# A change to a kernel

A Trainium2 kernel in Tile for eight cores. Each change is traced through the code before it is run; then its result is given, and at the end why.

## The inputs

From the reference program:

~~~python
kernel_name = 'mk_decoder_postln_d1_seqx_r4_a57417'
~~~

The reference program's inputs, by name, type and shape, before any split over the cores:

~~~text
x: bfloat16 [16, 256, 256]
ctx_1024: bfloat16 [16, 77, 256]
L0_attn_w_qkv: bfloat16 [768, 256]
L0_attn_w_out: bfloat16 [256, 256]
L0_attn_b_out: bfloat16 [256]
L0_xattn_Wq: bfloat16 [256, 256]
L0_xattn_bq: bfloat16 [256]
L0_xattn_Wk: bfloat16 [256, 256]
L0_xattn_bk: bfloat16 [256]
L0_xattn_Wv: bfloat16 [256, 256]
L0_xattn_bv: bfloat16 [256]
L0_ffn_ln1_weight: bfloat16 [256]
L0_ffn_ln1_bias: bfloat16 [256]
L0_ffn_ln2_weight: bfloat16 [256]
L0_ffn_ln2_bias: bfloat16 [256]
L0_ffn_qkv_weight: bfloat16 [384, 256]
L0_ffn_proj_weight: bfloat16 [256, 256]
L0_ffn_router_weight: bfloat16 [8, 256]
L0_ffn_moe_w1: bfloat16 [8, 256, 512]
L0_ffn_moe_w2: bfloat16 [8, 512, 256]
~~~

## The kernel

This version passes the check below.

~~~python
import numpy as np
import ml_dtypes
from concourse import mybir, bass
BF = mybir.dt.bfloat16
F32 = mybir.dt.float32
U32 = mybir.dt.uint32
AF = mybir.ActivationFunctionType
ALU = mybir.AluOpType
AX = mybir.AxisListType
EPS = 1e-5
ALL = [list(range(8))]
def input_shard_spec():
    b = ("core_a", "core_b", "hbm")
    return {"x": (b, None, None), "ctx_1024": (b, None, None)}
def _constants():
    p = np.arange(128)
    ident = np.eye(128)
    hmask = (p[:, None] // 16 == p[None, :] // 16).astype(np.float64)
    jt = np.arange(64) // 16
    kmask = np.where(p[:, None] < 64, 0.25, 1.0) * (p[:, None] // 16 % 4 == jt[None, :])
    seq = np.array([2 * (o % 8) + o // 8 for o in range(16)])
    neg = np.zeros((128, 128))
    neg[:16, :] = np.where(seq[:, None] > seq[p % 16][None, :], -1e30, 0.0)
    hot = np.zeros((128, 512))
    hot[:16, :] = np.arange(16)[:, None] == (np.arange(512)[None, :] % 16)
    cb = np.concatenate([hmask, kmask, neg, hot], 1).astype(ml_dtypes.bfloat16)
    eps = np.tile(np.array([[EPS, EPS * EPS, 1e-6, -1.0]]), (128, 1))
    iota = np.tile(np.arange(8)[None, :], (128, 1))
    cf = np.concatenate([eps, iota], 1).astype(np.float32)
    return ident.astype(ml_dtypes.bfloat16), cb, cf
def kernel(tc, ins, outs):
    nc = tc.nc
    out = outs[0]
    V, A, T, P, SP = nc.vector, nc.scalar, nc.tensor, nc.gpsimd, nc.sync
    id_np, cb_np, cf_np = _constants()
    id_d = nc.inline_tensor(id_np, name="id_tab")
    cb_d = nc.inline_tensor(cb_np, name="cb_tab")
    cf_d = nc.inline_tensor(cf_np, name="cf_tab")
    with (
        tc.sbuf_pool(name="sb", bufs=1) as sb,
        tc.sbuf_pool(name="wk", bufs=2) as wk,
        tc.psum_pool(name="ps", bufs=1) as pp,
    ):
        def psA(name, shape, dt=F32):
            return pp.tile(shape, dt, tag="A", bufs=3, name=name)
        def psH(name, shape, dt=F32):
            return pp.tile(shape, dt, tag="H", bufs=3, name=name)
        def psY(name, shape, dt=F32):
            return pp.tile(shape, dt, tag="Y", bufs=2, name=name)
        turn = [0]
        def psB(name, shape, dt=F32):
            turn[0] += 1
            return (psY if turn[0] % 5 in (2, 4) else psH)(name, shape, dt)
        t_in = sb.tile
        ident_t = t_in([128, 128], BF, name="ident")
        x_sb = t_in([128, 2, 2, 256], BF, name="x_sb")
        wkv = t_in([128, 4, 256], BF, name="wkv")
        wqq = t_in([128, 2, 256], BF, name="wqq")
        cb = t_in([128, 832], BF, name="cb")
        cf = t_in([128, 12], F32, name="cf")
        ctx = t_in([77, 2, 256], BF, name="ctx")
        wq = t_in([128, 2, 256], BF, name="wq")
        wkk = t_in([128, 2, 256], BF, name="wkk")
        wv = t_in([128, 2, 256], BF, name="wv")
        wo = t_in([128, 2, 256], BF, name="wo")
        vec = t_in([10, 128], BF, name="vec")
        brow = t_in([1, 2, 256], BF, name="brow")
        wf = t_in([128, 3, 256], BF, name="wf")
        wp = t_in([128, 2, 256], BF, name="wp")
        wr = t_in([8, 256], BF, name="wr")
        w1 = t_in([128, 8, 2, 512], BF, name="w1")
        w2 = t_in([128, 8, 4, 256], BF, name="w2")
        def rows(k):
            return ins[k].rearrange("(t p) c -> p t c", p=128)
        A.dma_start(out=ident_t[:], in_=id_d[:, :])
        SP.dma_start(out=x_sb[:, 0], in_=ins["x"][:, 0:128, :].rearrange("s p c -> p s c"))
        A.dma_start(out=wkv[:], in_=rows("L0_attn_w_qkv")[:, 2:6])
        SP.dma_start(out=x_sb[:, 1], in_=ins["x"][:, 128:256, :].rearrange("s p c -> p s c"))
        A.dma_start(out=wqq[:], in_=rows("L0_attn_w_qkv")[:, 0:2])
        SP.dma_start(out=cf[:], in_=cf_d[:, :])
        SP.dma_start(out=cb[:], in_=cb_d[:, :])
        SP.dma_start(out=wo[:], in_=rows("L0_attn_w_out"))
        SP.dma_start(out=wkk[:], in_=rows("L0_xattn_Wk"))
        SP.dma_start(out=wq[:], in_=rows("L0_xattn_Wq"))
        SP.dma_start(out=ctx[:], in_=ins["ctx_1024"].rearrange("s k c -> k s c"))
        P.dma_start(out=brow[:, 0, :], in_=ins["L0_attn_b_out"].rearrange("(o c) -> o c", o=1))
        for i, k in enumerate(["L0_xattn_bq", "L0_ffn_ln1_weight", "L0_ffn_ln1_bias", "L0_ffn_ln2_weight", "L0_ffn_ln2_bias"]):
            P.dma_start(out=vec[2 * i:2 * i + 2, :], in_=ins[k].rearrange("(t p) -> t p", p=128))
        P.dma_start(out=brow[:, 1, :], in_=ins["L0_xattn_bv"].rearrange("(o c) -> o c", o=1))
        SP.dma_start(out=wv[:], in_=rows("L0_xattn_Wv"))
        SP.dma_start(out=wf[:], in_=rows("L0_ffn_qkv_weight"))
        SP.dma_start(out=wp[:], in_=rows("L0_ffn_proj_weight"))
        SP.dma_start(out=wr[:], in_=ins["L0_ffn_router_weight"][:, :])
        for e in range(0, 8, 2):
            SP.dma_start(out=w1[:, e:e + 2], in_=ins["L0_ffn_moe_w1"][e:e + 2].rearrange("e (t p) f -> p e t f", p=128))
            SP.dma_start(out=w2[:, e:e + 2], in_=ins["L0_ffn_moe_w2"][e:e + 2].rearrange("e (t p) c -> p e t c", p=128))
        ident = ident_t[:]
        hmask = cb[:, 0:128]
        kmask = cb[:, 128:192]
        negm = cb[0:16, 192:320]
        hot = cb[0:16, 320:832]
        eps1 = cf[:, 0:1]
        eps2 = cf[:, 1:2]
        eps6 = cf[:, 2:3]
        neg1 = cf[:, 3:4]
        iota8 = cf[:, 4:12]
        A.preload_act_table_set("natural_log_exp_and_others")
        wz = t_in([128, 256], BF, name="wz")
        V.memset(wz[:], 0.5)
        onest = t_in([128, 512], BF, name="onest")
        V.memset(onest[:], 1.0)
        ones = onest[0:1, 0:128]
        mhalf = t_in([128, 8], F32, name="mhalf")
        P.memset(mhalf[:], -0.5)
        ebase = t_in([128, 8], F32, name="ebase")
        P.memset(ebase[:], float(np.e))
        identf_t = t_in([128, 128], F32, name="identf")
        P.tensor_copy(identf_t[:], ident)
        identf = identf_t[:]
        pw = psA("pw", [128, 256])
        for i in range(14):
            T.matmul(pw[:], wz[:, 0:128], wz[:], start=True, stop=True)
        nr = [t_in([128, 2, 256], BF, name=f"nr{h}") for h in range(2)]
        xr = [t_in([128, 2, 256], F32, name=f"xr{h}") for h in range(2)]
        every = [[t_in([128, 8, 256], BF, name=f"every{h}{s}") for s in range(2)] for h in range(2)]
        ev = [0]
        def evac(o, i):
            ev[0] ^= 1
            if ev[0]:
                V.tensor_copy(o, i)
            else:
                A.copy(o, i)
        with tc.collective(
            replica_groups=ALL,
            shared_outs=[t[:] for t in (*nr, *xr, *every[0], *every[1])],
            sems=9,
        ) as cc:
            xT = t_in([128, 2, 512], BF, name="xT")
            for h in range(2):
                pt = psA("pt", [128, 2, 256], BF)
                for s in range(2):
                    for kt in range(2):
                        T.transpose(pt[:, kt, s * 128:(s + 1) * 128], x_sb[:, h, s, kt * 128:(kt + 1) * 128], ident)
                evac(xT[:, :, h * 256:(h + 1) * 256], pt[:])
            wkvT = t_in([128, 2, 512], BF, name="wkvT")
            for kt in range(2):
                pt = psB("ptw", [128, 512], BF)
                for o in range(4):
                    T.transpose(pt[:, o * 128:(o + 1) * 128], wkv[:, o, kt * 128:(kt + 1) * 128], ident)
                evac(wkvT[:, kt, :], pt[:])
            wqT = t_in([128, 2, 256], BF, name="wqT")
            pt = psB("ptw", [128, 2, 256], BF)
            for kt in range(2):
                for o in range(2):
                    T.transpose(pt[:, kt, o * 128:(o + 1) * 128], wqq[:, o, kt * 128:(kt + 1) * 128], ident)
            evac(wqT[:], pt[:])
            def elu1(dst, src):
                e = wk.tile([128, 512], BF, name="elu_e", tag="elu_e")
                A.activation(e[:], src, AF.Exp, bias=neg1)
                V.scalar_tensor_tensor(dst, e[:], 1.0, src, ALU.min, ALU.max)
            k_sb = [t_in([128, 2, 256], BF, name=f"k_sb{h}") for h in range(2)]
            v_sb = [t_in([128, 2, 256], BF, name=f"v_sb{h}") for h in range(2)]
            qT = t_in([128, 2, 512], BF, name="qT")
            for h in range(2):
                pk = psB("pk", [128, 512])
                T.matmul(pk[:], ones, onest[0:1, :], start=True, stop=False, skip_group_check=True)
                for s in range(2):
                    t = (2 * h + s) * 128
                    for kt in range(2):
                        T.matmul(pk[:, s * 256:(s + 1) * 256], xT[:, kt, t:t + 128], wkvT[:, kt, 0:256], start=False, stop=kt == 1, skip_group_check=True)
                elu1(k_sb[h][:].rearrange("p s c -> p (s c)"), pk[:])
            for h in range(2):
                pvv = psA("pvv", [128, 2, 256])
                for s in range(2):
                    t = (2 * h + s) * 128
                    for kt in range(2):
                        T.matmul(pvv[:, s, :], xT[:, kt, t:t + 128], wkvT[:, kt, 256:512], start=kt == 0, stop=kt == 1)
                evac(v_sb[h][:], pvv[:])
            for h in range(2):
                pq = psB("pq", [128, 2, 256])
                T.matmul(pq[:].rearrange("p a t -> p (a t)"), ones, onest[0:1, :], start=True, stop=False, skip_group_check=True)
                for hh in range(2):
                    for kt in range(2):
                        T.matmul(pq[:, hh, :], wqT[:, kt, hh * 128:(hh + 1) * 128], xT[:, kt, h * 256:(h + 1) * 256], start=False, stop=kt == 1, skip_group_check=True)
                elu1(qT[:, h], pq[:].rearrange("p a t -> p (a t)"))
            pks = psA("pks", [128, 4, 128])
            pkv = psA("pkv", [128, 4, 128])
            for dst, rhs in ((pks, None), (pkv, v_sb)):
                for s in range(2):
                    for hh in range(2):
                        c = slice(hh * 128, (hh + 1) * 128)
                        for h in range(2):
                            r = onest[:, 0:128] if rhs is None else rhs[h][:, s, c]
                            T.matmul(dst[:, 2 * s + hh, :], k_sb[h][:, s, c], r, start=h == 0, stop=h == 1)
            ksm = t_in([128, 4, 128], BF, name="ksm")
            kvm = t_in([128, 4, 128], BF, name="kvm")
            V.tensor_tensor(ksm[:], pks[:], hmask.unsqueeze(1).to_broadcast([128, 4, 128]), ALU.mult)
            V.tensor_tensor(kvm[:], pkv[:], hmask.unsqueeze(1).to_broadcast([128, 4, 128]), ALU.mult)
            oT = t_in([128, 2, 2, 256], BF, name="oT")
            def linear(h, ps):
                pd = ps("pd", [128, 2, 2, 128])
                pn = ps("pn", [128, 2, 2, 128])
                for i, (dst, m) in enumerate(((pd, ksm), (pn, kvm))):
                    for hh in range(2):
                        for s in range(2):
                            t = (2 * hh + s) * 128
                            T.matmul(dst[:, hh, s, :], m[:, 2 * s + hh, :], qT[:, h, t:t + 128], start=True, stop=True)
                    if i == 0:
                        yield
                yield
                z = wk.tile([128, 512], F32, name="z", tag="z")
                A.activation(z[:], pd[:].rearrange("p a s t -> p (a s t)"), AF.Ln, bias=eps6)
                A.activation(z[:], z[:], AF.Exp, scale=-1.0)
                yield
                V.tensor_tensor(oT[:, h].rearrange("p a t -> p (a t)"), pn[:].rearrange("p a s t -> p (a s t)"), z[:], ALU.mult)
            woT = t_in([128, 2, 256], BF, name="woT")
            wvT = t_in([128, 2, 256], BF, name="wvT")
            def transposed(src, dst, ps):
                pt = ps("ptw", [128, 2, 256], BF)
                for kt in range(2):
                    for o in range(2):
                        T.transpose(pt[:, kt, o * 128:(o + 1) * 128], src[:, o, kt * 128:(kt + 1) * 128], ident)
                A.copy(dst[:], pt[:])
            ctxT = t_in([128, 2, 154], BF, name="ctxT")
            vT = t_in([128, 10], F32, name="vT")
            vTb = t_in([128, 10], BF, name="vTb")
            mth = t_in([128, 2, 256], BF, name="mth")
            mtl = t_in([128, 2, 256], BF, name="mtl")
            vvh = t_in([128, 2], BF, name="vvh")
            vvl = t_in([128, 2], BF, name="vvl")
            gh = t_in([128, 2, 154], BF, name="gh")
            gl = t_in([128, 2, 154], BF, name="gl")
            vrh = t_in([1, 154], BF, name="vrh")
            vrl = t_in([1, 154], BF, name="vrl")
            def key_prep():
                transposed(wo, woT, psY)
                pt = psH("ptw", [128, 2, 2, 78], BF)
                for kt in range(2):
                    for s in range(2):
                        T.transpose(pt[:, kt, s, 0:77], ctx[:, s, kt * 128:(kt + 1) * 128], ident[0:77, 0:77])
                V.tensor_copy(ctxT[:].rearrange("p a (s k) -> p a s k", s=2), pt[:, :, :, 0:77])
                pt = psH("ptw", [128, 10], BF)
                T.transpose(pt[:], vec[:, :], ident[0:10, 0:10])
                V.tensor_copy(vTb[:], pt[:])
                V.tensor_copy(vT[:], pt[:])
                yield
                pm = psH("pm", [128, 2, 256])
                for ct in range(2):
                    for d in range(2):
                        T.matmul(pm[:, ct, :], wkk[:, d, ct * 128:(ct + 1) * 128], wq[:, d, :], start=d == 0, stop=d == 1)
                yield
                A.copy(mth[:], pm[:])
                yield
                V.tensor_tensor(mtl[:], pm[:], mth[:], ALU.subtract)
                yield
                puv = psH("puv", [128, 2])
                for ct in range(2):
                    for d in range(2):
                        T.matmul(puv[:, ct:ct + 1], wkk[:, d, ct * 128:(ct + 1) * 128], vTb[:, d:d + 1], start=d == 0, stop=d == 1)
                pg = psH("pg", [128, 2, 154])
                for ct in range(2):
                    n = 0
                    for w in (mth, mtl):
                        for c2 in range(2):
                            T.matmul(pg[:, ct, :], w[:, c2, ct * 128:(ct + 1) * 128], ctxT[:, c2, :], start=n == 0, stop=n == 3)
                            n += 1
                yield
                V.tensor_copy(vvh[:], puv[:])
                V.tensor_tensor(vvl[:], puv[:], vvh[:], ALU.subtract)
                yield
                pr = psH("pr", [1, 154])
                n = 0
                for w in (vvh, vvl):
                    for c2 in range(2):
                        T.matmul(pr[:], w[:, c2:c2 + 1], ctxT[:, c2, :], start=n == 0, stop=n == 3)
                        n += 1
                yield
                A.copy(gh[:], pg[:])
                A.copy(vrh[:], pr[:])
                yield
                V.tensor_tensor(gl[:], pg[:], gh[:], ALU.subtract)
                V.tensor_tensor(vrl[:], pr[:], vrh[:], ALU.subtract)
            warm = []
            def moments(srcs, nm, part=None):
                n = len(srcs)
                if part is not None:
                    st, mv = part
                    for i in range(n):
                        V.bn_aggr(mv[:, i, :], st[:, i, :])
                    return mv
                st = wk.tile([128, n, 6], F32, name="st" + nm, tag="st", bufs=4)
                mv = wk.tile([128, n, 2], F32, name="mv" + nm, tag="mv", bufs=6)
                for i, src in enumerate(srcs):
                    V.bn_stats(st[:, i, :], src)
                if nm == "2":
                    return st, mv
                for i in range(n):
                    V.bn_aggr(mv[:, i, :], st[:, i, :])
                return mv
            def neg_mr(mv, r, nm):
                nb = wk.tile([128, 2, 1], F32, name="nb" + nm, tag="nb", bufs=4)
                V.scalar_tensor_tensor(nb[:], mv[:, :, 0:1], -1.0, r, ALU.mult, ALU.mult)
                return nb
            x2f = t_in([128, 2, 2, 256], F32, name="x2f")
            ns = [t_in([128, 2, 256], BF, name=f"ns{h}") for h in range(2)]
            xs = [t_in([128, 2, 256], F32, name=f"xs{h}") for h in range(2)]
            vh = t_in([77, 2, 256], BF, name="vh")
            vl = t_in([77, 2, 256], BF, name="vl")
            def value_prep():
                transposed(wv, wvT, psH)
                yield
                pv = psY("pv", [77, 2, 256])
                for s in range(2):
                    for c2 in range(2):
                        T.matmul(pv[:, s, :], ctxT[:, c2, s * 77:(s + 1) * 77], wvT[:, c2, :], start=c2 == 0, stop=False)
                    T.matmul(pv[:, s, :], onest[0:1, 0:77], brow[:, 1, :], start=False, stop=True)
                yield
                A.copy(vh[:], pv[:])
                yield
                V.tensor_tensor(vl[:], pv[:], vh[:], ALU.subtract)
            def send(h):
                cc.remote_dma_broadcast_einops(nr[h][:], ns[h][:], remote_sem=cc.sems[2 * h], rearrange="R (b S) t c -> S (R b) t c")
                cc.remote_dma_broadcast_einops(xr[h][:], xs[h][:], remote_sem=cc.sems[2 * h + 1], rearrange="R (b S) t c -> S (R b) t c")
                cc.wait_inc(cc.sems[2 * h], 16, acquire=[nr[h][:]])
                cc.wait_inc(cc.sems[2 * h + 1], 16, acquire=[xr[h][:]])
            def stage2(h, ps):
                py = [ps("py", [128, 256]) for s in range(2)]
                for s in range(2):
                    T.matmul(py[s][:], ident, x_sb[:, h, s, :], start=True, stop=False)
                    T.matmul(py[s][:], ones, brow[:, 0, :], start=False, stop=False)
                for s in range(2):
                    for hh in range(2):
                        T.matmul(py[s][:], oT[:, h, hh, s * 128:(s + 1) * 128], woT[:, hh, :], start=False, stop=hh == 1)
                yield
                mv = moments([py[0][:], py[1][:]], "1")
                yield
                r = wk.tile([128, 2, 1], F32, name="r1", tag="r1")
                A.activation(r[:], mv[:, :, 1:2], AF.Ln, bias=eps1)
                A.activation(r[:], r[:], AF.Exp, scale=-0.5)
                yield
                nb = neg_mr(mv, r[:], "1")
                yield
                V.tensor_scalar(x2f[:, h, 0, :], py[0][:], mv[:, 0, 0:1], r[:, 0], ALU.subtract, ALU.mult)
                A.activation(x2f[:, h, 1, :], py[1][:], AF.Identity, bias=nb[:, 1], scale=r[:, 1])
                yield
                px = ps("px", [128, 2, 2, 128])
                for s in range(2):
                    for kt in range(2):
                        T.transpose(px[:, s, kt, :], x2f[:, h, s, kt * 128:(kt + 1) * 128], identf)
                yield
                xh = wk.tile([128, 2, 2, 128], BF, name="xh", tag="xh")
                xl = wk.tile([128, 2, 2, 128], BF, name="xl", tag="xl")
                A.copy(xh[:], px[:])
                yield
                V.tensor_tensor(xl[:], px[:], xh[:], ALU.subtract)
                yield
                pc = ps("pc", [128, 2, 80])
                for s in range(2):
                    k = slice(s * 77, (s + 1) * 77)
                    for a, g in ((xh, gh), (xh, gl)):
                        for kt in range(2):
                            T.matmul(pc[:, s, 0:77], a[:, s, kt, :], g[:, kt, k], start=g is gh and kt == 0, stop=False)
                    T.matmul(pc[:, s, 0:77], ones, vrh[:, k], start=False, stop=False)
                    T.matmul(pc[:, s, 0:77], ones, vrl[:, k], start=False, stop=False)
                    for kt in range(2):
                        T.matmul(pc[:, s, 0:77], xl[:, s, kt, :], gh[:, kt, k], start=False, stop=kt == 1)
                yield
                nmx = wk.tile([128, 2], F32, name="nmx", tag="nmx")
                V.tensor_reduce(nmx[:], pc[:, :, 0:77], AX.X, ALU.max, negate=True)
                yield
                pe = wk.tile([128, 2, 77], BF, name="pe", tag="pe")
                sm = wk.tile([128, 2], F32, name="sm", tag="sm")
                for s in range(2):
                    A.activation(pe[:, s, :], pc[:, s, 0:77], AF.Exp, bias=nmx[:, s:s + 1], accum_out=sm[:, s:s + 1])
                yield
                rs = wk.tile([128, 2], F32, name="rsm", tag="rsm")
                V.reciprocal(rs[:], sm[:])
                yield
                ppt = ps("ppt", [77, 2, 128], BF)
                for s in range(2):
                    T.transpose(ppt[:, s, :], pe[:, s, :], ident)
                yield
                pT = wk.tile([77, 2, 128], BF, name="pT", tag="pT")
                V.tensor_copy(pT[:], ppt[:])
                yield
                po = ps("po", [128, 2, 256])
                for s in range(2):
                    T.matmul(po[:, s, :], pT[:, s, :], vh[:, s, :], start=True, stop=False)
                    T.matmul(po[:, s, :], pT[:, s, :], vl[:, s, :], start=False, stop=True)
                yield
                y2 = wk.tile([128, 2, 256], F32, name="y2", tag="y2")
                for s in range(2):
                    V.scalar_tensor_tensor(y2[:, s, :], po[:, s, :], rs[:, s:s + 1], x2f[:, h, s, :], ALU.mult, ALU.add)
                yield
                part = moments([y2[:, 0, :], y2[:, 1, :]], "2")
                yield
                mv = moments([None, None], "2", part)
                yield
                r = wk.tile([128, 4, 1], F32, name="r2", tag="r2")
                A.activation(r[:, 0:2], mv[:, :, 1:2], AF.Ln, bias=eps1)
                A.activation(r[:, 2:4], mv[:, :, 1:2], AF.Ln, bias=eps2, scale=1.0 + EPS)
                A.activation(r[:], r[:], AF.Exp, scale=-0.5)
                yield
                for s in range(2):
                    V.tensor_scalar(ns[h][:, s, :], y2[:, s, :], mv[:, s, 0:1], r[:, 2 + s], ALU.subtract, ALU.mult)
                for s in range(2):
                    P.tensor_scalar(xs[h][:, s, :], y2[:, s, :], mv[:, s, 0:1], r[:, s], ALU.subtract, ALU.mult)
                yield
                send(h)
            wqf = t_in([128, 2, 256], BF, name="wqf")
            wkvp = t_in([128, 2, 576], BF, name="wkvp")
            wpp = t_in([128, 2, 256], BF, name="wpp")
            wpT = t_in([64, 4, 256], BF, name="wpT")
            wrT = t_in([128, 2, 8], F32, name="wrT")
            def third_prep():
                for kt in range(2):
                    pt = psY("ptw", [128, 384], BF)
                    for o in range(3):
                        T.transpose(pt[:, o * 128:(o + 1) * 128], wf[:, o, kt * 128:(kt + 1) * 128], ident)
                    for ih in range(2):
                        A.mul(
                            wqf[:, kt, ih * 128:(ih + 1) * 128].rearrange("p (i j d) -> p i j d", i=2, j=4),
                            pt[:, 0:256].rearrange("p (j ih i d) -> p ih i j d", j=4, ih=2, i=2)[:, ih],
                            0.25,
                        )
                    diag = wkvp[:, kt, :].rearrange("p (j x) -> p j x", x=144)[:, :, 0:128].rearrange("p j (a y) -> p j a y", a=2)[:, :, :, 0:16]
                    A.copy(diag, pt[:, 256:384].rearrange("p (a j d) -> p j a d", a=2, j=4))
                    if kt:
                        yield
                pt = psY("ptw", [64, 4, 256], BF)
                for i in range(4):
                    for o in range(2):
                        T.transpose(pt[:, i, o * 128:(o + 1) * 128], wpp[:, o, i * 64:(i + 1) * 64], ident)
                A.copy(wpT[:], pt[:])
                yield
                pt = psY("ptw", [128, 2, 8], BF)
                for kt in range(2):
                    T.transpose(pt[:, kt, :], wr[:, kt * 128:(kt + 1) * 128], ident[0:8, 0:8])
                V.tensor_copy(wrT[:], pt[:])
            P.memset(wkvp[:], 0.0)
            for o in range(2):
                P.tensor_copy(wpp[:, o, :].rearrange("p (i j d) -> p j i d", i=4, j=4), wp[:, o, :].rearrange("p (j i d) -> p j i d", j=4, i=4))
            l2T = [t_in([128, 2, 256], BF, name=f"l2T{h}") for h in range(2)]
            acc = [t_in([128, 2, 256], F32, name=f"acc{h}") for h in range(2)]
            gw = [t_in([128, 2, 8], F32, name=f"gw{h}") for h in range(2)]
            def pow_rstd(mv, nm):
                n = mv.shape[1]
                ve = wk.tile([128, n, 1], F32, name="ve" + nm, tag="ve" + nm)
                r = wk.tile([128, n, 1], F32, name="r" + nm, tag="r" + nm)
                V.tensor_scalar(ve[:], mv[:, :, 1:2], EPS, None, ALU.add)
                P.tensor_tensor(r[:], ve[:], mhalf[:, 0:n].unsqueeze(2), ALU.pow)
                return r
            def act_rstd(mv, nm):
                r = wk.tile([128, 1, 1], F32, name="ra" + nm, tag="ra" + nm)
                A.activation(r[:], mv[:, :, 1:2], AF.Ln, bias=eps1)
                A.activation(r[:], r[:], AF.Exp, scale=-0.5)
                return r
            def attn(h):
                p1 = psH if h else psA
                tT = wk.tile([128, 2, 256], BF, name="tT", tag="tT")
                pts = []
                for kt in range(2):
                    pt = p1("pnt", [128, 256], BF)
                    for sl in range(2):
                        T.transpose(pt[:, sl * 128:(sl + 1) * 128], nr[h][:, sl, kt * 128:(kt + 1) * 128], ident)
                    pts.append(pt)
                yield
                for kt in range(2):
                    o = tT[:, kt, :].rearrange("p (b l r) -> p l r b", b=16, l=2)
                    i = pts[kt][:].rearrange("p (l r b) -> p l r b", l=2, r=8)
                    w, b = vT[:, 2 + kt:3 + kt], vT[:, 4 + kt:5 + kt]
                    if kt or h:
                        A.activation(o, i, AF.Identity, bias=b, scale=w)
                    else:
                        V.tensor_scalar(o, i, w, b, ALU.mult, ALU.add)
                yield
                pk = [p1("pk3", [128, 2, 256]) for u in range(2)]
                pq = [psY("pq3", [128, 2, 128]) for u in range(2)]
                for u in range(2):
                    for ih in range(2):
                        for kt in range(2):
                            T.matmul(pq[u][:, ih, :], wqf[:, kt, ih * 128:(ih + 1) * 128], tT[:, kt, u * 128:(u + 1) * 128], start=kt == 0, stop=kt == 1)
                for j in range(4):
                    for kt in range(2):
                        T.matmul(pk[j // 2][:, j % 2, :], wkvp[:, kt, j * 128:(j + 1) * 128], tT[:, kt, :], start=kt == 0, stop=kt == 1)
                yield
                q3 = wk.tile([64, 16, 2, 2, 16], BF, name="q3", tag="q3")
                for u in range(2):
                    for il in range(2):
                        o = q3[:, 8 * u:8 * u + 8, :, il, :].rearrange("p b a s -> p a b s")
                        i = pq[u][64 * il:64 * il + 64].rearrange("p a (b s) -> p a b s", b=8)
                        A.copy(o, i)
                yield
                kv = wk.tile([128, 16, 4, 16], BF, name="kv", tag="kv")
                for u in range(2):
                    o = kv[:, :, 2 * u:2 * u + 2, :].rearrange("p b j t -> p j b t")
                    i = pk[u][:].rearrange("p j (b t) -> p j b t", b=16)
                    if u != h:
                        A.copy(o, i)
                    else:
                        V.tensor_copy(o, i)
                yield
                pS = p1("pS", [128, 512])
                T.matmul(pS[:], negm, hot, start=True, stop=False, skip_group_check=True)
                for b in range(16):
                    lhs = q3[:, b].rearrange("p a l s -> p (a l s)")
                    pb = 64 * (b // 2 % 2)
                    cg = 64 * (b // 4 * 2 + b % 2)
                    T.matmul(pS[pb:pb + 64, cg:cg + 64], lhs, kv[0:64, b].rearrange("p j t -> p (j t)"), start=False, stop=True, skip_group_check=True)
                yield
                pV = psY("pV", [128, 8, 64], BF)
                for g in range(8):
                    T.transpose(pV[:, g, :], kv[64:128, 2 * g:2 * g + 2].rearrange("p b j t -> p (b j t)"), ident[64:128, 64:128])
                vb = wk.tile([128, 8, 64], BF, name="vb", tag="vb")
                A.copy(vb[:], pV[:])
                yield
                S3 = pS[:].rearrange("p (g t) -> p g t", t=16)
                mx = wk.tile([128, 32], F32, name="mx", tag="mx")
                V.tensor_reduce(mx[:], S3, AX.X, ALU.max)
                yield
                sd = wk.tile([128, 512], F32, name="sd", tag="sd")
                V.tensor_tensor(sd[:].rearrange("p (g t) -> p g t", t=16), S3, mx[:].unsqueeze(2).to_broadcast([128, 32, 16]), ALU.subtract)
                yield
                se = wk.tile([128, 512], BF, name="se", tag="se")
                se3 = se[:].rearrange("p (g t) -> p g t", t=16)
                A.activation(se[:], sd[:], AF.Exp)
                yield
                ssum = wk.tile([128, 32], F32, name="ssum", tag="ssum")
                V.tensor_reduce(ssum[:], se3, AX.X, ALU.add)
                V.reciprocal(ssum[:], ssum[:])
                yield
                pb3 = wk.tile([128, 512], BF, name="pb3", tag="pb3")
                V.tensor_tensor(pb3[:].rearrange("p (g t) -> p g t", t=16), se3, ssum[:].unsqueeze(2).to_broadcast([128, 32, 16]), ALU.mult)
                yield
                pT3 = wk.tile([128, 512], BF, name="pT3", tag="pT3")
                for u in range(2):
                    pP = psA("pP", [128, 256], BF)
                    for g in range(2):
                        c = (2 * u + g) * 128
                        T.transpose(pP[:, g * 128:(g + 1) * 128], pb3[:, c:c + 128], ident)
                    if u:
                        A.copy(pT3[:, 256:512], pP[:])
                    else:
                        V.tensor_copy(pT3[:, 0:256], pP[:])
                yield
                aT = wk.tile([64, 4, 16, 16], BF, name="aT", tag="aT")
                for r in range(2):
                    pO = psA("pO", [64, 8, 64])
                    rr = slice(64 * r, 64 * r + 64)
                    for g in range(8):
                        T.matmul(pO[:, g, :], vb[rr, g, :], pT3[rr, g * 64:(g + 1) * 64], start=True, stop=True)
                    src = pO[:].rearrange("p g (i s) -> p i s g", i=4)
                    dst = aT[:].rearrange("p i s (g r) -> p r i s g", r=2)[:, r]
                    if r:
                        A.copy(dst, src)
                    else:
                        V.tensor_copy(dst, src)
                yield
                mvs, rr2, n2s, l2fs, pls, hids = [], [], [], [], [], []
                pfs = [psA("pf", [128, 256]) for sl in range(2)]
                for sl in range(2):
                    for i in range(4):
                        lhs = aT[:, i, sl * 8:(sl + 1) * 8, :].rearrange("p s b -> p (s b)")
                        T.matmul(pfs[sl][:], lhs, wpT[:, i, :], start=i == 0, stop=i == 3)
                def hidden(sl):
                    hid = wk.tile([128, 256], F32, name="hid", tag="hid", bufs=3)
                    V.tensor_tensor(hid[:], pfs[sl][:], xr[h][:, sl, :], ALU.add)
                    hids.append(hid)
                def stats(sl):
                    mv = moments([hids[sl][:]], "3")
                    rr2.append(pow_rstd(mv, "3") if h or sl else act_rstd(mv, "3"))
                    P.tensor_tensor(acc[h][:, sl, :], hids[sl][:], xr[h][:, sl, :], ALU.add)
                    mvs.append(mv)
                def normed(sl):
                    n2 = wk.tile([128, 256], F32, name="n2", tag="n2")
                    V.tensor_scalar(n2[:], hids[sl][:], mvs[sl][:, 0, 0:1], rr2[sl][:, 0], ALU.subtract, ALU.mult)
                    pl = [psA("pl", [128, 128]) for kt in range(2)]
                    for kt in range(2):
                        T.transpose(pl[kt][:], n2[:, kt * 128:(kt + 1) * 128], identf)
                    return pl
                hidden(0)
                stats(0)
                yield
                hidden(1)
                yield
                for sl in range(2):
                    pl = normed(sl)
                    yield
                    c = slice(sl * 128, (sl + 1) * 128)
                    l2f = wk.tile([128, 2, 128], F32, name="l2f", tag="l2f")
                    for kt in range(2):
                        w, b = vT[:, 6 + kt:7 + kt], vT[:, 8 + kt:9 + kt]
                        if kt and (h or sl):
                            A.activation(l2T[h][:, kt, c], pl[kt][:], AF.Identity, bias=b, scale=w)
                        else:
                            V.tensor_scalar(l2T[h][:, kt, c], pl[kt][:], w, b, ALU.mult, ALU.add)
                    yield
                    if sl == 0:
                        stats(1)
                        yield
                    for kt in range(2):
                        w, b = vT[:, 6 + kt:7 + kt], vT[:, 8 + kt:9 + kt]
                        V.tensor_scalar(l2f[:, kt, :], pl[kt][:], w, b, ALU.mult, ALU.add)
                    yield
                    pr = psA("prr", [128, 8])
                    for kt in range(2):
                        T.matmul(pr[:], l2f[:, kt, :], wrT[:, kt, :], start=kt == 0, stop=kt == 1)
                    lg = wk.tile([128, 8], F32, name="lg", tag="lg")
                    V.tensor_copy(lg[:], pr[:])
                    m8 = wk.tile([128, 8], F32, name="m8", tag="m8")
                    i8 = wk.tile([128, 8], U32, name="i8", tag="i8")
                    V.max_with_indices(m8[:], i8[:], lg[:])
                    yield
                    ge = wk.tile([128, 8], F32, name="ge", tag="ge")
                    gd = wk.tile([128, 8], F32, name="gd", tag="gd")
                    gs = wk.tile([128, 1], F32, name="gs", tag="gs")
                    V.tensor_scalar(ge[:], m8[:], m8[:, 0:1], None, ALU.subtract)
                    A.activation(ge[:], ge[:], AF.Tanh, scale=0.5)
                    V.tensor_scalar(gd[:], ge[:], -1.0, 1.0, ALU.mult, ALU.add)
                    V.reciprocal(gd[:], gd[:])
                    V.scalar_tensor_tensor(ge[:], ge[:], 1.0, gd[:], ALU.add, ALU.mult)
                    V.tensor_reduce(gs[:], ge[:], AX.X, ALU.add)
                    V.reciprocal(gs[:], gs[:])
                    f2 = wk.tile([128, 2], F32, name="f2", tag="f2")
                    V.tensor_copy(f2[:], i8[:, 0:2])
                    V.tensor_scalar(ge[:, 0:2], ge[:, 0:2], gs[:], None, ALU.mult)
                    g1 = wk.tile([128, 8], F32, name="g1", tag="g1")
                    V.tensor_scalar(g1[:], iota8, f2[:, 0:1], ge[:, 0:1], ALU.is_equal, ALU.mult)
                    V.tensor_scalar(gw[h][:, sl, :], iota8, f2[:, 1:2], ge[:, 1:2], ALU.is_equal, ALU.mult)
                    V.tensor_tensor(gw[h][:, sl, :], gw[h][:, sl, :], g1[:], ALU.add)
                    yield
            def moe_up(h, sl, e):
                c = slice(sl * 128, (sl + 1) * 128)
                ph = psH("ph", [128, 4, 128])
                for ft in range(4):
                    for kt in range(2):
                        T.matmul(ph[:, ft, :], w1[:, e, kt, ft * 128:(ft + 1) * 128], l2T[h][:, kt, c], start=kt == 0, stop=kt == 1)
                hs = wk.tile([128, 4, 128], BF, name="hs", tag="hs", bufs=7)
                A.activation(hs[:], ph[:], AF.Gelu_apprx_tanh)
                return hs
            def moe_down(h, sl, e, hs, spare=False):
                py = (psH if spare else psY)("pyy", [128, 256])
                for ft in range(4):
                    T.matmul(py[:], hs[:, ft, :], w2[:, e, ft, :], start=ft == 0, stop=ft == 3)
                V.scalar_tensor_tensor(acc[h][:, sl, :], py[:], gw[h][:, sl, e:e + 1], acc[h][:, sl, :], ALU.mult, ALU.add)
            def finish(h, sl):
                fo = t_in([128, 256], BF, name=f"fo{h}{sl}")
                mv = moments([acc[h][:, sl, :]], "4")
                last = h == 1 and sl == 1
                r = act_rstd(mv, "4") if last else pow_rstd(mv, "4")
                V.tensor_scalar(fo[:], acc[h][:, sl, :], mv[:, 0, 0:1], r[:, 0], ALU.subtract, ALU.mult)
                ev_t = every[h][sl]
                k = 4 + 2 * h + sl
                view = out.rearrange("(R l) (q b r) c -> l q R b (r c)", l=2, q=2, r=8)[sl, h]
                parts = [(slice(0, 64), cc.sems[k], SP), (slice(64, 128), cc.sems[8], A)] if last else [(slice(0, 128), cc.sems[k], SP)]
                for c, sem, _ in parts:
                    cc.remote_dma_broadcast_einops(ev_t[c], fo[c], remote_sem=sem, repeat="R p c -> S p R c")
                for c, sem, eng in parts:
                    cc.wait_inc(sem, 16, acquire=[ev_t[c]])
                    eng.dma_start(out=view[c.start // 16:c.stop // 16], in_=ev_t[c].rearrange("p r c -> p (r c)"))
            def fill(n, src=None):
                for i in range(n):
                    T.matmul(warm[-1][:], wz[:, 0:128], (wz[:] if src is None else src), start=True, stop=True)
            E = mybir.EngineType
            L, G = attn(0), attn(1)
            F, S = stage2(0, psA), stage2(1, psH)
            K, W, X = key_prep(), value_prep(), third_prep()
            n0, n1 = linear(0, psA), linear(1, psY)
            def go(*gs):
                for g in gs:
                    next(g, None)
            def lead(n=1):
                go(*[L] * n)
            def lag(n=1):
                go(*[G] * n)
            units = [(h, sl, e) for h in range(2) for sl in range(2) for e in range(8)]
            with tc.manual_schedule(engines={E.PE, E.Activation, E.DVE}):
                go(K, n0, K, n0, n0)
                go(n1, n0, K)
                go(n1, W, n1)
                go(F, K, K, W)
                go(F, F, K, K)
                go(F, F, n1)
                go(K, K)
                go(F, F, W, F, W)
                go(F, S)
                go(F, F, F, F, F)
                go(S, S, S)
                go(F, F, F, F)
                go(S, F)
                go(S, S, X)
                go(F, F)
                warm.append(psH("pwf", [128, 256]))
                fill(3)
                go(L, S, L)
                go(L, S, L, L)
                go(S, S)
                go(L, L, L)
                go(S, S, S)
                go(L)
                go(S)
                go(S)
                fill(4)
                go(L)
                fill(6)
                go(X, L, L, S)
                fill(5)
                go(L, X, S, S)
                fill(3)
                go(L, S, S)
                fill(5)
                go(L)
                fill(2)
                go(L)
                fill(7)
                go(L)
                A.preload_act_table_set("gelu_apprx_tanh_and_others")
                go(G, L, G)
                live = [(units[0], moe_up(*units[0]))]
                live.append((units[1], moe_up(*units[1])))
                go(L, L)
                go(G, G)
            with tc.manual_schedule(engines={E.PE}):
                with tc.high_priority(offset=300):
                    lead(1)
                live.append((units[2], moe_up(*units[2])))
                go(G)
                with tc.high_priority(offset=300):
                    lead(2)
                live.append((units[3], moe_up(*units[3])))
                with tc.high_priority(offset=300):
                    lead(1)
                go(G)
                plan = [2, 1, 1, 2, 1, 1, 1, 1, 0, 1, 1] + [1] * 30
                def step(i, u):
                    if u is not None:
                        live.append((u, moe_up(*u)))
                        if u == units[-1]:
                            A.preload_act_table_set("natural_log_exp_and_others")
                    lead(1)
                    (h, sl, e), hs = live.pop(0)
                    moe_down(h, sl, e, hs, u is None and e in (5, 7))
                    if e == 7 and units.index((h, sl, e)) != 7:
                        finish(h, sl)
                    if (h, sl, e) == (0, 1, 5):
                        finish(0, 0)
                    if i < 11:
                        with tc.high_priority(offset=200):
                            lag(plan[i])
                    else:
                        lag(plan[i])
                for i, u in enumerate(units[4:-1]):
                    step(i, u)
            with tc.manual_schedule(engines={E.PE, E.Activation}):
                for i, u in enumerate([units[-1]] + [None] * 4):
                    step(27 + i, u)
~~~

## The check

Each version is built for the chip and then run in the instruction-level simulator with its race detector on. The run must end, and the outputs must be finite and agree with the reference within bounds. A version can fail by a data race, a semaphore race, a deadlock, NaN or inf, wrong values, a read of memory that it has not written, or a refusal by the build. The simulator fills memory that was never written with NaN and refuses most reads of bytes that still belong to an earlier tile. Tile gives a tile its slot at its first write; tiles of one tag take their slots in the order in which the code first writes them, while other ready work may be reordered; a deadlock over slots is found when the kernel is built. The race detector takes semaphore waits and drains, with what follows from them, as order. Queue order serves between TensorE's matmuls and transposes, except in the row-tile case below; on another engine it does not order a compute instruction's write after an earlier compute instruction's read, whatever the distance. It also counts as data races, when nothing orders them, two engines on one PSUM bank and 32-partition quadrant, reads included; two matmuls from different row tiles of one tiling mode into one bank and quadrant; and two Pool instructions in which different Q7 cores both read or both write the same 16 partitions, the cores being counted from each operand's start partition. A wait on an engine's compute instruction covers its earlier compute instructions. Most reads of SBUF or PSUM bytes last written under another tensor's name are refused, padding included.

## Change 1, to the kernel above

~~~diff
--- before.py
+++ after.py
@@ -701,25 +701,27 @@
                 go(S)
                 go(S)
                 fill(4)
+                go(L, S)
+                fill(6)
+                go(L, S, S, L, S, S)
+                go(X)
+                fill(5)
+                go(L, X)
+                fill(3)
                 go(L)
-                fill(6)
-                go(X, L, L, S)
-                fill(5)
-                go(L, X, S, S)
-                fill(3)
-                go(L, S, S)
                 fill(5)
                 go(L)
+                go(G, G)
                 fill(2)
-                go(L)
-                fill(7)
-                go(L)
+                go(L, G)
+                fill(3)
+                go(L, G)
                 A.preload_act_table_set("gelu_apprx_tanh_and_others")
-                go(G, L, G)
+                go(L, G)
                 live = [(units[0], moe_up(*units[0]))]
                 live.append((units[1], moe_up(*units[1])))
                 go(L, L)
-                go(G, G)
+                go(G)
             with tc.manual_schedule(engines={E.PE}):
                 with tc.high_priority(offset=300):
                     lead(1)
@@ -731,7 +733,7 @@
                 with tc.high_priority(offset=300):
                     lead(1)
                 go(G)
-                plan = [2, 1, 1, 2, 1, 1, 1, 1, 0, 1, 1] + [1] * 30
+                plan = [1, 1, 0, 2, 1, 1, 1, 1, 0, 1, 1] + [1] * 30
                 def step(i, u):
                     if u is not None:
                         live.append((u, moe_up(*u)))
~~~

### Trace

1. Hunks in order.
 - Hunk 1 reorders the tail of the first `manual_schedule` block (PE, Activation, DVE). `S` segments 17 to 21 move earlier and `X` segment 2 moves relative to `L` 11 and 12. `G` is started earlier, and the fills are regrouped (the last is now `fill(3)`). It touches tags H (pwf, pnt, pk3, pS, ph), Y (ptw, pq3), A and the wk tags, plus `cc.sems[2]` and `[3]` by position only.
 - Hunk 2 changes `plan` from `[2, 1, 1, 2, ...]` to `[1, 1, 0, 2, ...]`, which moves `lag` calls.
 - No shape, operand, index or semaphore number changes.

2. Segment numbers. Calls before the hunk give `S` 16 segments (1; 2-4; 5; 6-7; 8; 9; 10-11; 12-14; 15; 16), `L` 9 and `X` 1. The old tail ran L10, X2, L11, L12, S17, L13, X3, S18, S19, L14, S20, S21, L15, L16, L17, G1, L18, G2, up0, up1, L19, L20, G3, G4. The new tail runs L10, S17, L11, S18, S19, L12, S20, S21, X2, L13, X3, L14, L15, G1, G2, L16, G3, L17, G4, L18, G5, up0, up1, L19, L20, G6. `L` still ends the block at 20. Every generator is still advanced in its own order, and `S`, `X` and `L` as often as before, so for these only interleaving can fail.

3. Does the `plan` meet the old position again? Old: G5 and G6 in the second block, then i0 gives G7-8, i1 G9, i2 G10, i3 G11-12. New: `go(G)` twice gives G7 and G8, then i0 G9, i1 G10, i2 none, i3 G11-12. From i3 on the two agree, so `l2T[1]`, `gw[1]` and `acc[1]` are produced at the same steps as before, each ahead of the instructions of the units with h=1 that read it. Nothing is skipped.

4. Does `G1` run ahead of its data? G1 transposes `nr[h][:, sl, ...]` with h=1. `nr[1]` is filled by `send(1)` in S21, whose `cc.wait_inc(cc.sems[2 * h], 16, acquire=[nr[h][:]])` is traced before G1 in the new order too. `ns[1]` comes from S20 (`V.tensor_scalar`) and `xs[1]` from S20 (`P.tensor_scalar`), both before S21. `xr[1]` is first read in G15. PE may stall at G1 for peers, but every peer's send depends only on work queued ahead of its own G1, so no cycle of cores forms. The semaphores 2 and 3 keep one round of increments each.

5. Tag H has 3 slots, and `pwf` keeps one until its last fill. Does starting G before that fill exhaust it? H order is py, py, px, pwf, pc, ppt, po, pnt0, pnt1, pk0, pk1, ph0, ph1, pS.
 - At G1, pwf is live. `ppt` was read for the last time in S14 (`V.tensor_copy(pT[:], ppt[:])`) and `po` in S16 (y2). Two slots are therefore free for pnt0 and pnt1.
 - G2 reads both on Activation, since `if kt or h` is true for h=1. That frees two slots for pk0 and pk1 in G3. Now pwf, pk0 and pk1 fill the tag.
 - The next H writer is up0. Before it stand the last `fill(3)`, on PE directly after G3, and G5, which reads both pk tiles. That frees pwf, pk0 and pk1.
 - up0 and up1 take two and pS in G6 the third, with every release traced earlier.
 Slots come from a free set rather than a strict ring: in the original, po is the third H tile after pwf while pwf is still filled later. No wait points forward, so no deadlock arises in the block.

6. H in the second block. pS stays from G6 until G9 (`sd`), now at i0. up2, up3 and up4 therefore circulate through the two slots of ph0 and ph1. Each ph is released by its own `A.activation(hs[:], ph[:], AF.Gelu_apprx_tanh)`, which needs an `hs` buffer. hs has 7, and at most five units are live at once (four, plus the one appended in `step`). G8 and G9 are DVE work that depends on pS alone and on mx. All resolve.

7. Tag Y has 2 slots: pV (L7), X2, X3, pq0, pq1 (G3), pV (G7), then pyy. X2 is read by `A.copy(wpT[:], pt[:])` and X3 by `V.tensor_copy(wrT[:], pt[:])`, both before G3. pq0 and pq1 are read by the G4 copies before G7 writes pV, and pV is emptied by `A.copy(vb[:], pV[:])` in the same segment. G7 now stands ahead of the first `moe_down`, so pyy finds pq's other slot free. This closes.

8. From L10 on, tag A (3 slots) is used by `L` from 13 on and by `G` only from G13 (pP). L14 pO, L15 pf, L17 pl and L21 prr keep their order. G13 still falls at i4, after `L` has finished at i2. No new overlap.

9. Prepared operands: wpT (X2) is needed by L15 and wrT (X3) by L21, and both are written earlier. wqf and wkvp belong to X1 and the Pool memset, before L3. vT comes from `key_prep`. Nothing unwritten is read.

10. SBUF tags with bufs=2 (tT, q3, kv, mx, sd, se and so on) hold one tile for `L` and one for `G`, so early G2 to G5 never reuses a live slot. mv (6) and st (4) merely see S17 sooner. r2 is allocated once by F and once by S.

11. Activation tables: S19's Ln and Exp and L15's `act_rstd` stand before the gelu preload. Between it and up0 Activation runs one of G5's copies, and the Trainium skill's activation page says copy and identity sit in every set. G2's Identity now precedes the preload, which is equally harmless. L18 with kt=0 or 1 and h=sl=0 uses DVE.

12. Collisions: each PSUM tile owns its slot, and Tile derives cross-engine waits from accesses, so the new neighbours (PE fill into pwf beside Activation reading pnt) lie in different banks. The fills are never read, so fewer of them changes only timing.

13. Forecast: the riskiest new access is pk0 and pk1 in G3 while pwf still holds a slot. It is closed by G2's reads of pnt before, and by the last `fill(3)` and G5 before up0. No fault stands; a small residue remains for the scheduler's freedom in the second block.

Verdict before the run: it passes the check (chance of passing: 92 in 100).

### Result

The version passed the check.

## Why change 1 passed

A near version produced NaN or inf:

~~~text
concourse.bass_interp.WorkerFailure: Worker process crashed during simulation: 1 (exit code 1), 2 (exit code 1), 4 (exit code 1), 5 (exit code 1), 6 (exit code 1)
Worker 1 raised bass_rust.NonfiniteError: pnt_779 has 32768 nan elements, 100%
(The other workers' errors are in this exception's `raised`, and on stderr.)
~~~

From that version to this one:

~~~diff
--- before.py
+++ after.py
@@ -704,5 +704,5 @@
                 go(L, S)
                 fill(6)
-                go(L, S, L, S, S)
+                go(L, S, S, L, S, S)
                 go(X)
                 fill(5)
~~~

Each core's `attn(1)` begins with `T.transpose(pt[:, sl * 128:(sl + 1) * 128], nr[h][:, sl, kt * 128:(kt + 1) * 128], ident)`, and `nr[1]` is filled only by pushes from `send(1)`, the last of 21 segments in `stage2`. The rule comes from the code: `go` calls `next(g, None)`, so a generator advances only as often as it is listed, and a missing advance raises nothing. After the 16 earlier calls, `go(L, S)` and `go(L, S, S, L, S, S)` give exactly S17 to S21, and no later line lists `S`. `G` is first advanced afterwards, so `cc.wait_inc(..., acquire=[nr[h][:]])` is already declared and the transpose waits for the count.

The near version has `go(L, S, L, S, S)`: one `S` fewer. It stops at S20, after `ns[1]` and `xs[1]` are written. `send(1)` is never traced, so there is no push and no wait, and the transposes read the NaN fill. The message fits: `pnt_779` has 32768 elements, 128 × 256, the shape of `pnt`, all NaN. The tile is likely that of `attn(1)`, since `F` still sends `nr[0]`; the message does not name the half. Workers 1, 2, 4, 5 and 6 are reported as crashed.

On a chip. No chip run of this version is shown, and a pass in the simulator leaves that open.

The trace in hindsight. The forecast was right. Steps 2 and 4 decided it: step 2 counts S17 to S21 through the new order, and step 4 sets `send(1)` and its `acquire` before G1. The recount agrees: 16 segments, then 5. The new order of G7 to G12, the slots of tags H, Y and A, and the `plan` shift recount as written. Step 13 named `pk0` and `pk1` as the riskiest access; the near run shows that the count of `S` was the tighter point. The pass settles the doubt over scheduler freedom in the second block for the simulator only. Step 5 rests partly on slots coming from a free set, which it drew from the order of the passing kernel.

To carry over. When a hand-written schedule advances generators with `next(g, None)` and their calls are regrouped, count each generator's advances against its yields and check that the segment which sends comes before the first reader of the received buffer.
